# A change to a kernel

A Trainium2 kernel in raw Bass. Each change is traced through the code before it is run; then its result is given, and at the end why.

## The inputs

From the reference program:

~~~python
kernel_name = 'mk_dlrm_tower_d1_rec_r8_7b6c91'
~~~

The reference program's inputs, by name, type and shape:

~~~text
r_dense_features: float32 [512, 128]
ids: int32 [512, 26]
tbl_0: float32 [1250, 128]
tbl_1: float32 [125000, 128]
tbl_2: float32 [1000, 128]
tbl_3: float32 [12500, 128]
tbl_4: float32 [1250, 128]
tbl_5: float32 [1000, 128]
tbl_6: float32 [1250, 128]
tbl_7: float32 [12500, 128]
tbl_8: float32 [1000, 128]
tbl_9: float32 [1250, 128]
tbl_10: float32 [12500, 128]
tbl_11: float32 [12500, 128]
tbl_12: float32 [1250, 128]
tbl_13: float32 [1000, 128]
tbl_14: float32 [1000, 128]
tbl_15: float32 [1250, 128]
tbl_16: float32 [1000, 128]
tbl_17: float32 [1000, 128]
tbl_18: float32 [12500, 128]
tbl_19: float32 [1000, 128]
tbl_20: float32 [12500, 128]
tbl_21: float32 [12500, 128]
tbl_22: float32 [1250, 128]
tbl_23: float32 [12500, 128]
tbl_24: float32 [1250, 128]
tbl_25: float32 [1250, 128]
W_top1: float32 [607, 512]
b_top1: float32 [512]
W_top2: float32 [512, 256]
b_top2: float32 [256]
W_top3: float32 [256, 1]
~~~

## The kernel

This version passes the check below.

~~~python
import numpy as np
import concourse.bass as bass
from concourse import mybir
from contextlib import ExitStack
BATCH, FIELDS, DIM = 512, 26, 128
HID1, HID2 = 512, 256
TABLE_ROWS = [1250, 125000, 1000, 12500, 1250, 1000, 1250, 12500, 1000, 1250, 12500, 12500, 1250,
              1000, 1000, 1250, 1000, 1000, 12500, 1000, 12500, 12500, 1250, 12500, 1250, 1250]
LOOKUPS = 8
LOOKED_UP = [f for f in range(FIELDS) if TABLE_ROWS[f] == min(TABLE_ROWS)][:LOOKUPS]
GATHERED = [f for f in range(FIELDS) if f not in LOOKED_UP]
GATHERS = len(GATHERED)
LOOKUP_CHUNKS = 8
LOOKUP_PARTS = min(TABLE_ROWS) // LOOKUP_CHUNKS
DVE_CHUNKS = 6
ACT_CHUNKS = LOOKUP_CHUNKS - DVE_CHUNKS
TILE = 128
TILES = BATCH // TILE
QUAD = 4
GROUPS = TILE // QUAD
SLOTS = 32
FEATS = FIELDS + 1
RESIDENT = 1 + LOOKUPS
DIAGS = FEATS // 2
UNWRAPPED = FEATS - DIAGS
PER_BANK = 4
ROW_BANKS = (GATHERS + PER_BANK - 1) // PER_BANK
DVE_BANKS = [bank for bank in range(ROW_BANKS) if bank % 3 == 2]
ACT_BANKS = [bank for bank in range(ROW_BANKS) if bank not in DVE_BANKS]
EARLY_BANKS = 2
LATE_BANKS = 3
PLACES = 3
TABLE_BUFFERS = 2
SPLIT_BUFFERS = 3
WARM_UP = 9
GRAM_COLS = QUAD * FEATS
CHUNKS = 4
CHUNK_GROUPS = GROUPS // CHUNKS
PAIR_TILES = 3
PAIR_ROWS = DIAGS * FEATS // PAIR_TILES
def pair_row_order():
    row_of = {}
    row = DIM + FIELDS
    for f in range(FIELDS):
        row_of[(f, FIELDS)] = DIM + f
        for g in range(f + 1, FIELDS):
            row_of[(f, g)] = row
            row += 1
    feature = GATHERED + [FIELDS] + LOOKED_UP
    return np.array([row_of[tuple(sorted((feature[f], feature[(f + k) % FEATS])))]
                     for k in range(1, DIAGS + 1) for f in range(FEATS)])
def dlrm_tower(nc, dense, ids_gathered, ids_looked_up, gathered_tables, lookup_tables, w_pairs, w_dense, b1, w2, b2,
               w3, out):
    fp32 = mybir.dt.float32
    fp32r = mybir.dt.float32r
    i32 = mybir.dt.int32
    ALU = mybir.AluOpType
    ACT = mybir.ActivationFunctionType
    J1, J2 = HID1 // 128, HID2 // 128
    H1, H2 = J1 // 2, J2 // 2
    ctx = ExitStack()
    with ctx:
        def sb(name, shape, dt=fp32):
            return ctx.enter_context(nc.sbuf_tensor(name, shape, dt))
        def pb(name, shape):
            return ctx.enter_context(nc.psum_tensor(name, shape, fp32))
        def sem(name):
            return ctx.enter_context(nc.semaphore(name))
        ids_sb = sb("ids_sb", [128, TILES * GATHERS], i32)
        rows = [sb(f"rows{place}", [128, GATHERS, DIM]) for place in range(PLACES)]
        dense_rows = sb("dense_rows", [128, TILES, DIM])
        lookup_ids = sb("lookup_ids", [128, LOOKUPS, BATCH], i32)
        row_number_i = sb("row_number_i", [128, LOOKUP_CHUNKS], i32)
        row_number = sb("row_number", [128, LOOKUP_CHUNKS])
        minus_row_number = sb("minus_row_number", [128, LOOKUP_CHUNKS])
        distance = [sb(f"distance{i}", [LOOKUP_PARTS, BATCH]) for i in range(ACT_CHUNKS)]
        table = [sb(f"table{i}", [LOOKUP_PARTS, LOOKUP_CHUNKS * DIM]) for i in range(TABLE_BUFFERS)]
        table_high = [sb(f"table_high{i}", [LOOKUP_PARTS, LOOKUP_CHUNKS * DIM], fp32r)
                      for i in range(SPLIT_BUFFERS)]
        table_low = [sb(f"table_low{i}", [LOOKUP_PARTS, LOOKUP_CHUNKS * DIM], fp32r)
                      for i in range(SPLIT_BUFFERS)]
        one_hot = [[sb(f"one_hot{i}_{c}", [LOOKUP_PARTS, BATCH], fp32r) for c in range(LOOKUP_CHUNKS)]
                   for i in range(2)]
        dense_si = sb("dense_si", [128, TILES, QUAD, GROUPS])
        resident = sb("resident", [128, RESIDENT, BATCH])
        feats = sb("feats", [128, GROUPS, QUAD, SLOTS])
        gram = sb("gram", [128, GROUPS, FEATS])
        gram_by_sample = sb("gram_by_sample", [128, FEATS + DIAGS, SLOTS])
        pairs = sb("pairs", [128, DIAGS, FEATS])
        pairs_t = sb("pairs_t", [PAIR_ROWS, PAIR_TILES, TILE])
        h1_t = sb("h1_t", [128, J1, TILE])
        h2_t = sb("h2_t", [128, J2, TILE])
        y_row = sb("y_row", [1, BATCH])
        w_pairs_sb = sb("w_pairs_sb", [PAIR_ROWS, PAIR_TILES, HID1])
        w_dense2_sb = sb("w_dense2_sb", [128, 2, HID1])
        w2_sb = sb("w2_sb", [128, J1, HID2])
        w3_sb = sb("w3_sb", [128, J2])
        b1_sb = sb("b1_sb", [128, J1])
        b2_sb = sb("b2_sb", [128, J2])
        ones = sb("ones", [128, 128])
        ident = sb("ident", [128, 128])
        feats_ps = [pb(f"feats_ps{i}", [128, PER_BANK, TILE]) for i in range(2)]
        gram_ps = [pb(f"gram_ps{i}", [128, 2, 512]) for i in range(2)]
        pairs_ps = pb("pairs_ps", [128, 2, 512])
        early_gram_ps = [gram_ps[0][:, c, :].rearrange("p (n b) -> p n b", n=PER_BANK) for c in range(2)]
        bank_ps = [feats_ps[0], feats_ps[1], early_gram_ps[0], early_gram_ps[1], feats_ps[0]]
        assert ROW_BANKS <= len(bank_ps)
        h1_ps = gram_ps[1][:, :, 0:H1 * TILE].rearrange("p c (j b) -> p c j b", b=TILE)
        h2_ps = pairs_ps[:, :, 3 * TILE:(3 + H2) * TILE].rearrange("p c (j b) -> p c j b", b=TILE)
        y_ps = feats_ps[1][0:1, 0, :]
        lookup_ps = [gram_ps[1][:, c, :] for c in range(2)]
        ids_loaded = sem("ids_loaded")
        lookup_ids_loaded = [sem(f"lookup_ids_loaded{i}") for i in range(3)]
        table_loaded = [sem(f"table_loaded{i}") for i in range(TABLE_BUFFERS)]
        row_number_i_set = sem("row_number_i_set")
        row_number_set = sem("row_number_set")
        table_high_split = sem("table_high_split")
        table_low_split = sem("table_low_split")
        dve_one_hot_set = sem("dve_one_hot_set")
        act_one_hot_set = sem("act_one_hot_set")
        distance_set = sem("distance_set")
        looked_up = sem("looked_up")
        lookup_copied = sem("lookup_copied")
        dense_loaded = sem("dense_loaded")
        weights_loaded = sem("weights_loaded")
        ones_set = sem("ones_set")
        ident_set = sem("ident_set")
        padding_set = sem("padding_set")
        w_dense_summed = sem("w_dense_summed")
        dense_transposed = sem("dense_transposed")
        dense_copied = sem("dense_copied")
        gathered = [[sem(f"gathered{place}_{bank}") for bank in range(ROW_BANKS)] for place in range(PLACES)]
        bank_transposed = sem("bank_transposed")
        act_bank_copied = sem("act_bank_copied")
        dve_bank_copied = sem("dve_bank_copied")
        resident_placed = sem("resident_placed")
        chunk_computed = sem("chunk_computed")
        act_diag_copied = sem("act_diag_copied")
        dve_diag_copied = sem("dve_diag_copied")
        gram_turned = sem("gram_turned")
        act_pairs_packed = sem("act_pairs_packed")
        dve_pairs_packed = sem("dve_pairs_packed")
        pairs_turned = sem("pairs_turned")
        act_pairs_copied = sem("act_pairs_copied")
        dve_pairs_copied = sem("dve_pairs_copied")
        h1_computed = sem("h1_computed")
        act_h1_rectified = sem("act_h1_rectified")
        dve_h1_rectified = sem("dve_h1_rectified")
        h2_computed = sem("h2_computed")
        act_h2_rectified = sem("act_h2_rectified")
        dve_h2_rectified = sem("dve_h2_rectified")
        y_computed = sem("y_computed")
        y_copied = sem("y_copied")
        out_written = sem("out_written")
        WEIGHT_LOADS = 16 * 6
        def slots_of(bank):
            return range(bank * PER_BANK, min((bank + 1) * PER_BANK, GATHERS))
        dense_si_flat = dense_si[:, :, :, :].rearrange("p t s i -> p (t s i)")
        def tile_columns(t):
            return bass.ds(t * TILE, TILE)
        def by_slot(first, count):
            return feats[:, :, :, first:first + count].rearrange("p i s n -> p n (i s)")
        def copy_bank(engine_copy, bank):
            n = len(slots_of(bank))
            return engine_copy(by_slot(bank * PER_BANK, n), bank_ps[bank][:, 0:n, :])
        pairs_flat = pairs[:, :, :].rearrange("p k f -> p (k f)")
        def pair_view(first_f, count):
            base = gram_by_sample[:, 1 + first_f, first_f:first_f + 1]
            return bass.AP(base.tensor, base.offset, [list(base.ap[0]), [SLOTS, DIAGS], [SLOTS + 1, count]])
        def load_lookup_ids(engine, first, end, loaded):
            engine.dma_start(lookup_ids[:, first:end, :].rearrange("p n b -> p (n b)"),
                             ids_looked_up[first * BATCH:end * BATCH].partition_broadcast(128)).then_inc(loaded, 16)
        block = ctx.enter_context(nc.Block())
        @block.sync
        def _(sp):
            sp.dma_start(ids_sb[:, 0:TILES * GATHERS].rearrange("p (t f) -> p t f", t=TILES),
                         ids_gathered.rearrange("(t p) f -> p t f", p=TILE)).then_inc(ids_loaded, 16)
            def load_table(j):
                rows_first = 112 * LOOKUP_CHUNKS
                sp.dma_start(table[j % TABLE_BUFFERS][0:112, :],
                             lookup_tables[j][0:rows_first, :].rearrange("(p c) d -> p (c d)", c=LOOKUP_CHUNKS)
                             ).then_inc(table_loaded[j % TABLE_BUFFERS], 16)
                sp.dma_start(table[j % TABLE_BUFFERS][112:LOOKUP_PARTS, :],
                             lookup_tables[j][rows_first:, :].rearrange("(p c) d -> p (c d)", c=LOOKUP_CHUNKS)
                             ).then_inc(table_loaded[j % TABLE_BUFFERS], 16)
            load_table(0)
            sp.dma_start(dense_rows[:, :, :], dense.rearrange("(t p) d -> p t d", p=TILE)).then_inc(dense_loaded, 16)
            load_lookup_ids(sp, 1, 2, lookup_ids_loaded[1])
            load_table(1)
            load_lookup_ids(sp, 2, LOOKUPS, lookup_ids_loaded[2])
            for j in range(TABLE_BUFFERS, LOOKUPS):
                sp.wait_ge(table_low_split, j - TABLE_BUFFERS + 1)
                load_table(j)
            sp.dma_start(w_pairs_sb[:, :, :],
                         w_pairs.rearrange("(t p) n -> p t n", p=PAIR_ROWS)).then_inc(weights_loaded, 16)
            sp.dma_start(w2_sb[:, :, :], w2.rearrange("(j p) n -> p j n", p=128)).then_inc(weights_loaded, 16)
            sp.dma_start(w_dense2_sb[:, :, :], w_dense.rearrange("(c p) n -> p c n", c=2)).then_inc(weights_loaded, 16)
            with nc.allow_non_contiguous_dma(reason="bias and last-layer vectors, one value per partition"):
                sp.dma_start(b1_sb[:, :], b1.rearrange("(j p) -> p j", p=128)).then_inc(weights_loaded, 16)
                sp.dma_start(b2_sb[:, :], b2.rearrange("(j p) -> p j", p=128)).then_inc(weights_loaded, 16)
                sp.dma_start(w3_sb[:, :], w3.rearrange("(j p) o -> p (j o)", p=128)).then_inc(weights_loaded, 16)
            sp.wait_ge(y_copied, TILES)
            sp.dma_start(out, y_row[:, :]).then_inc(out_written, 16)
            sp.wait_ge(out_written, 16)
        @block.gpsimd
        def _(pool):
            nc.gpsimd.iota(row_number_i[:, :], pattern=[[1, LOOKUP_CHUNKS]], base=0,
                           channel_multiplier=LOOKUP_CHUNKS).then_inc(row_number_i_set, 1)
            nc.gpsimd.memset(ones[:, :], 1.0).then_inc(ones_set, 1)
            pool.wait_ge(ones_set, 1)
            nc.gpsimd.affine_select(out=ident[:, :], in_=ones[:, :], compare_op=ALU.is_equal, fill=0.0, base=0,
                                    pattern=[[-1, 128]], channel_multiplier=1).then_inc(ident_set, 1)
            pool.wait_ge(ids_loaded, 16)
            for t in range(TILES):
                place = min(t, PLACES - 1)
                for bank in range(ROW_BANKS):
                    if t >= PLACES:
                        pool.wait_ge(bank_transposed, (t - 1) * ROW_BANKS + bank + 1)
                        pool.nop(nofuse=True)
                    for slot in slots_of(bank):
                        ids_column = t * GATHERS + slot
                        nc.gpsimd.indirect_dma_start(
                            out=rows[place][:, slot, :], out_offset=None, in_=gathered_tables[slot],
                            in_offset=bass.IndirectOffsetOnAxis(ap=ids_sb[:, ids_column:ids_column + 1], axis=0),
                        ).then_inc(gathered[place][bank], 16)
        @block.tensor
        def _(pe):
            def look_up(j):
                if j >= 2:
                    pe.wait_ge(lookup_copied, j - 1)
                pe.wait_ge(table_high_split, j + 1)
                for c in range(LOOKUP_CHUNKS):
                    if c < DVE_CHUNKS:
                        pe.wait_ge(dve_one_hot_set, j * DVE_CHUNKS + c + 1)
                    else:
                        pe.wait_ge(act_one_hot_set, j * ACT_CHUNKS + c - DVE_CHUNKS + 1)
                    nc.tensor.matmul(lookup_ps[j % 2], table_high[j % SPLIT_BUFFERS][:, c * DIM:(c + 1) * DIM],
                                     one_hot[j % 2][c][:, :], start=(c == 0), stop=False)
                pe.wait_ge(table_low_split, j + 1)
                for c in range(LOOKUP_CHUNKS):
                    last = nc.tensor.matmul(lookup_ps[j % 2], table_low[j % SPLIT_BUFFERS][:, c * DIM:(c + 1) * DIM],
                                            one_hot[j % 2][c][:, :], start=False, stop=(c == LOOKUP_CHUNKS - 1))
                last.then_inc(looked_up, 1)
            def transpose_bank(t, place, bank):
                if bank in (2, 3) and place > 0:
                    pe.wait_ge(act_diag_copied, t * CHUNKS - 1)
                    pe.wait_ge(dve_diag_copied, t * CHUNKS - 1)
                if bank >= 4:
                    pe.wait_ge(act_bank_copied, t * len(ACT_BANKS) + (ACT_BANKS.index(bank - 4) + 1))
                tiles_here = t - (PLACES - 2) if place == PLACES - 1 else 1
                pe.wait_ge(gathered[place][bank], tiles_here * (16 * len(slots_of(bank))))
                for slot in slots_of(bank):
                    last = nc.tensor.transpose(bank_ps[bank][:, slot % PER_BANK, :], rows[place][:, slot, :],
                                               ident[:, :])
                last.then_inc(bank_transposed, 1)
            def second_layer(t):
                pe.wait_ge(act_h1_rectified, t + 1)
                for k in range(J1):
                    if k == H1:
                        pe.wait_ge(dve_h1_rectified, t + 1)
                    for j in range(J2):
                        last = nc.tensor.matmul(h2_ps[:, j // H2, j % H2, :], w2_sb[:, k, j * 128:(j + 1) * 128],
                                                h1_t[:, k, :], start=(k == 0), stop=(k == J1 - 1))
                        if k == J1 - 1 and j % H2 == H2 - 1:
                            last.then_inc(h2_computed, 1)
            def third_layer(t):
                for k in range(J2):
                    if k == 0:
                        pe.wait_ge(act_h2_rectified, t + 1)
                    if k == H2:
                        pe.wait_ge(dve_h2_rectified, t + 1)
                    last = nc.tensor.matmul(y_ps, w3_sb[:, k:k + 1], h2_t[:, k, :], start=(k == 0), stop=(k == J2 - 1))
                last.then_inc(y_computed, 1)
            def interact_and_classify(t, led, followed):
                pe.wait_ge(act_bank_copied, t * len(ACT_BANKS) + len(ACT_BANKS))
                pe.wait_ge(dve_bank_copied, t * len(DVE_BANKS) + len(DVE_BANKS))
                pe.wait_ge(resident_placed, t + 1)
                for chunk in range(CHUNKS):
                    if chunk == 1 and led:
                        pe.wait_ge(act_h1_rectified, t)
                        pe.wait_ge(dve_h1_rectified, t)
                    if chunk >= 2:
                        pe.wait_ge(act_diag_copied, t * CHUNKS + (chunk - 1))
                        pe.wait_ge(dve_diag_copied, t * CHUNKS + (chunk - 1))
                    for q in range(CHUNK_GROUPS):
                        i = chunk * CHUNK_GROUPS + q
                        bank, at = q // PER_BANK, q % PER_BANK
                        last = nc.tensor.matmul(
                            gram_ps[chunk % 2][:, bank, at * GRAM_COLS:(at + 1) * GRAM_COLS].rearrange(
                                "p (s g) -> p s g", s=QUAD),
                            feats[:, i, :, :].rearrange("p s f -> p (s f)"),
                            feats[:, i, :, 0:FEATS], start=True, stop=True)
                    last.then_inc(chunk_computed, 1)
                if followed:
                    for bank in range(EARLY_BANKS):
                        transpose_bank(t + 1, 2 if led else 1, bank)
                if led:
                    second_layer(t - 1)
                pe.wait_ge(weights_loaded, WEIGHT_LOADS)
                pe.wait_ge(w_dense_summed, 1)
                pe.wait_ge(act_diag_copied, t * CHUNKS + CHUNKS)
                pe.wait_ge(dve_diag_copied, t * CHUNKS + CHUNKS)
                for j in range(J1):
                    nc.tensor.matmul(h1_ps[:, j // H1, j % H1, :], w_dense2_sb[:, 0, j * 128:(j + 1) * 128],
                                     dense_si_flat[:, tile_columns(t)], start=(j % H1 == 0), stop=False,
                                     skip_group_check=True)
                if led:
                    pe.wait_ge(act_h2_rectified, t)
                    pe.wait_ge(dve_h2_rectified, t)
                pe.wait_ge(act_pairs_packed, t + 1)
                pe.wait_ge(dve_pairs_packed, t + 1)
                for k in range(PAIR_TILES):
                    last = nc.tensor.transpose(pairs_ps[0:PAIR_ROWS, k // 2, (k % 2) * TILE:(k % 2 + 1) * TILE],
                                               pairs_flat[:, k * PAIR_ROWS:(k + 1) * PAIR_ROWS], ident[:, :])
                    if k % 2 == 1 or k == PAIR_TILES - 1:
                        last.then_inc(pairs_turned, 1)
                if led:
                    if followed:
                        pe.wait_ge(act_bank_copied, (t + 1) * len(ACT_BANKS) + (ACT_BANKS.index(1) + 1))
                    third_layer(t - 1)
                if followed:
                    for bank in range(EARLY_BANKS, LATE_BANKS):
                        transpose_bank(t + 1, 2 if led else 1, bank)
                pe.wait_ge(act_pairs_copied, t + 1)
                for half in range(2):
                    for k in range(PAIR_TILES):
                        if k == PAIR_TILES - 1 and half == 0:
                            pe.wait_ge(dve_pairs_copied, t + 1)
                        for j in range(half * H1, (half + 1) * H1):
                            last = nc.tensor.matmul(h1_ps[:, half, j % H1, :],
                                                    w_pairs_sb[:, k, j * 128:(j + 1) * 128], pairs_t[:, k, :],
                                                    start=False, stop=(k == PAIR_TILES - 1), skip_group_check=True)
                    last.then_inc(h1_computed, 1)
                    if half == 0 and followed:
                        for bank in range(LATE_BANKS, ROW_BANKS):
                            transpose_bank(t + 1, 2 if led else 1, bank)
            pe.wait_ge(ones_set, 1)
            for _ in range(WARM_UP):
                nc.tensor.matmul(y_ps, ones[:, 0:1], ones[:, :], start=True, stop=True)
            pe.wait_ge(ident_set, 1)
            pe.wait_ge(dense_loaded, 16)
            for t in range(TILES):
                last = nc.tensor.transpose(pairs_ps[:, 0, t * TILE:(t + 1) * TILE], dense_rows[:, t, :], ident[:, :])
            last.then_inc(dense_transposed, 1)
            for j in range(LOOKUPS):
                look_up(j)
                if j < ROW_BANKS:
                    transpose_bank(0, 0, j)
            for bank in range(LOOKUPS, ROW_BANKS):
                transpose_bank(0, 0, bank)
            pe.wait_ge(lookup_copied, LOOKUPS)
            pe.wait_ge(dense_copied, 1)
            interact_and_classify(0, False, True)
            with pe.Fori(1, TILES - 1) as t:
                interact_and_classify(t, True, True)
            interact_and_classify(TILES - 1, True, False)
            second_layer(TILES - 1)
            third_layer(TILES - 1)
        def copy_diagonal(engine_copy, chunk, s):
            return engine_copy(
                gram[SLOTS * s:SLOTS * (s + 1), chunk * CHUNK_GROUPS:(chunk + 1) * CHUNK_GROUPS, :].rearrange(
                    "p (c q) g -> p c q g", c=2),
                gram_ps[chunk % 2][SLOTS * s:SLOTS * (s + 1), :, 0:PER_BANK * GRAM_COLS].rearrange(
                    "p c (q s g) -> p c q s g", q=PER_BANK, s=QUAD)[:, :, :, s, :])
        ACT_SAMPLES = 2
        @block.scalar
        def _(act):
            def split_table_high(j):
                act.wait_ge(table_loaded[j % TABLE_BUFFERS], (j // TABLE_BUFFERS + 1) * 32)
                if j >= SPLIT_BUFFERS:
                    act.wait_ge(looked_up, j - SPLIT_BUFFERS + 1)
                nc.scalar.copy(table_high[j % SPLIT_BUFFERS][:, :], table[j % TABLE_BUFFERS][:, :]
                               ).then_inc(table_high_split, 1)
            def copy_lookup(j):
                act.wait_ge(looked_up, j + 1)
                if j == LOOKUPS - 1:
                    act.wait_ge(resident_placed, 1)
                nc.scalar.copy(resident[:, 1 + j, :], lookup_ps[j % 2]).then_inc(lookup_copied, 1)
            def copy_transposed_bank(t, bank):
                act.wait_ge(bank_transposed, t * ROW_BANKS + (bank + 1))
                copy_bank(nc.scalar.copy, bank).then_inc(act_bank_copied, 1)
            def set_one_hot(j):
                if j == 0:
                    act.wait_ge(row_number_set, 1)
                act.wait_ge(lookup_ids_loaded[min(j, 2)], 16)
                if j >= 2:
                    act.wait_ge(looked_up, j - 1)
                if j > 0:
                    act.wait_ge(act_one_hot_set, j * ACT_CHUNKS)
                for n in range(ACT_CHUNKS):
                    c = DVE_CHUNKS + n
                    nc.scalar.activation(distance[n][:, :], lookup_ids[0:LOOKUP_PARTS, j, :], ACT.Abs,
                                         bias=minus_row_number[0:LOOKUP_PARTS, c:c + 1]).then_inc(distance_set, 1)
                for n in range(ACT_CHUNKS):
                    act.wait_ge(distance_set, j * ACT_CHUNKS + n + 1)
                    nc.scalar.activation(one_hot[j % 2][DVE_CHUNKS + n][:, :], distance[n][:, :], ACT.Relu, bias=1.0,
                                         scale=-1.0).then_inc(act_one_hot_set, 1)
            def rectify_second_layer(t):
                act.wait_ge(h2_computed, t * 2 + 1)
                for j in range(H2):
                    last = nc.scalar.activation(h2_t[:, j, :], h2_ps[:, 0, j, :], ACT.Relu, bias=b2_sb[:, j:j + 1])
                last.then_inc(act_h2_rectified, 1)
            def copy_result(t):
                act.wait_ge(y_computed, t + 1)
                nc.scalar.copy(y_row[:, tile_columns(t)].rearrange("p (i s) -> p s i", s=QUAD),
                               y_ps.rearrange("p (s i) -> p s i", s=QUAD)).then_inc(y_copied, 1)
            def interact_and_classify(t, led, followed):
                for chunk in range(CHUNKS):
                    act.wait_ge(chunk_computed, t * CHUNKS + (chunk + 1))
                    for s in range(ACT_SAMPLES):
                        last = copy_diagonal(nc.scalar.copy, chunk, s)
                    last.then_inc(act_diag_copied, 1)
                if followed:
                    for bank in range(EARLY_BANKS):
                        copy_transposed_bank(t + 1, bank)
                act.wait_ge(gram_turned, t * 2 + 1)
                nc.scalar.copy(pairs[:, :, 0:UNWRAPPED], pair_view(0, UNWRAPPED)).then_inc(act_pairs_packed, 1)
                if led:
                    rectify_second_layer(t - 1)
                act.wait_ge(pairs_turned, t * 2 + 1)
                nc.scalar.copy(pairs_t[:, 0:2, :].rearrange("p k b -> p (k b)"),
                               pairs_ps[0:PAIR_ROWS, 0, 0:2 * TILE]).then_inc(act_pairs_copied, 1)
                if led:
                    copy_result(t - 1)
                act.wait_ge(weights_loaded, WEIGHT_LOADS)
                act.wait_ge(h1_computed, t * 2 + 1)
                for j in range(H1):
                    last = nc.scalar.activation(h1_t[:, j, :], h1_ps[:, 0, j, :], ACT.Relu, bias=b1_sb[:, j:j + 1])
                last.then_inc(act_h1_rectified, 1)
                if followed:
                    for bank in ACT_BANKS[EARLY_BANKS:]:
                        copy_transposed_bank(t + 1, bank)
            load_lookup_ids(act, 0, 1, lookup_ids_loaded[0])
            split_table_high(0)
            set_one_hot(0)
            act.wait_ge(dense_transposed, 1)
            nc.scalar.copy(resident[:, 0, :], pairs_ps[:, 0, :])
            nc.scalar.copy(dense_si[:, :, :, :], pairs_ps[:, 0, :].rearrange("p (t i s) -> p t s i", t=TILES, s=QUAD)
                           ).then_inc(dense_copied, 1)
            split_table_high(1)
            for j in range(LOOKUPS):
                if j + 1 < LOOKUPS:
                    set_one_hot(j + 1)
                if j + 2 < LOOKUPS:
                    split_table_high(j + 2)
                copy_lookup(j)
                if j in ACT_BANKS:
                    copy_transposed_bank(0, j)
            interact_and_classify(0, False, True)
            with act.Fori(1, TILES - 1) as t:
                interact_and_classify(t, True, True)
            interact_and_classify(TILES - 1, True, False)
            rectify_second_layer(TILES - 1)
            copy_result(TILES - 1)
        @block.vector
        def _(dve):
            def set_one_hot(j):
                dve.wait_ge(lookup_ids_loaded[min(j, 2)], 16)
                if j >= 2:
                    dve.wait_ge(looked_up, j - 1)
                for c in range(DVE_CHUNKS):
                    nc.vector.tensor_scalar(one_hot[j % 2][c][:, :], lookup_ids[0:LOOKUP_PARTS, j, :],
                                            row_number[0:LOOKUP_PARTS, c:c + 1], None,
                                            ALU.is_equal).then_inc(dve_one_hot_set, 1)
            def split_table_low(j):
                dve.wait_ge(table_high_split, j + 1)
                nc.vector.tensor_tensor(table_low[j % SPLIT_BUFFERS][:, :], table[j % TABLE_BUFFERS][:, :],
                                        table_high[j % SPLIT_BUFFERS][:, :], ALU.subtract).then_inc(table_low_split, 1)
            def copy_transposed_bank(t, bank):
                dve.wait_ge(bank_transposed, t * ROW_BANKS + (bank + 1))
                copy_bank(nc.vector.tensor_copy, bank).then_inc(dve_bank_copied, 1)
            def place_resident(t):
                nc.vector.tensor_copy(by_slot(GATHERS, RESIDENT),
                                      resident[:, :, tile_columns(t)]).then_inc(resident_placed, 1)
            def rectify_second_layer(t):
                dve.wait_ge(h2_computed, t * 2 + 2)
                for j in range(H2, J2):
                    last = nc.vector.tensor_scalar(h2_t[:, j, :], h2_ps[:, 1, j - H2, :], b2_sb[:, j:j + 1], 0.0,
                                                   ALU.add, ALU.max)
                last.then_inc(dve_h2_rectified, 1)
            def interact_and_classify(t, led, followed):
                for chunk in range(CHUNKS):
                    dve.wait_ge(chunk_computed, t * CHUNKS + (chunk + 1))
                    for s in range(ACT_SAMPLES, QUAD):
                        last = copy_diagonal(nc.vector.tensor_copy, chunk, s)
                    last.then_inc(dve_diag_copied, 1)
                dve.wait_ge(act_diag_copied, (t + 1) * CHUNKS)
                dve.wait_ge(dve_diag_copied, (t + 1) * CHUNKS)
                nc.vector.transpose(gram_by_sample[:, 0:FEATS, :],
                                    gram[:, :, :].rearrange("p i g -> p g i")).then_inc(gram_turned, 1)
                nc.vector.transpose(gram_by_sample[:, FEATS:FEATS + DIAGS, :],
                                    gram[:, :, 0:DIAGS].rearrange("p i g -> p g i")).then_inc(gram_turned, 1)
                dve.wait_ge(gram_turned, t * 2 + 2)
                nc.vector.tensor_copy(pairs[:, :, UNWRAPPED:FEATS],
                                      pair_view(UNWRAPPED, FEATS - UNWRAPPED)).then_inc(dve_pairs_packed, 1)
                if led:
                    rectify_second_layer(t - 1)
                dve.wait_ge(pairs_turned, t * 2 + 2)
                nc.vector.tensor_copy(pairs_t[:, 2, :], pairs_ps[0:PAIR_ROWS, 1, 0:TILE]).then_inc(dve_pairs_copied, 1)
                if followed:
                    place_resident(t + 1)
                    for bank in DVE_BANKS:
                        copy_transposed_bank(t + 1, bank)
                dve.wait_ge(h1_computed, t * 2 + 2)
                for j in range(H1, J1):
                    last = nc.vector.tensor_scalar(h1_t[:, j, :], h1_ps[:, 1, j - H1, :], b1_sb[:, j:j + 1], 0.0,
                                                   ALU.add, ALU.max)
                last.then_inc(dve_h1_rectified, 1)
            nc.vector.memset(feats[:, :, :, FEATS:SLOTS], 0.0).then_inc(padding_set, 1)
            dve.wait_ge(row_number_i_set, 1)
            nc.vector.tensor_copy(row_number[:, :], row_number_i[:, :])
            nc.vector.tensor_scalar(minus_row_number[:, :], row_number_i[:, :], -1.0, None,
                                    ALU.mult).then_inc(row_number_set, 1)
            dve.wait_ge(row_number_set, 1)
            set_one_hot(0)
            split_table_low(0)
            for j in range(LOOKUPS):
                if j + 1 < LOOKUPS:
                    set_one_hot(j + 1)
                    split_table_low(j + 1)
                if j in DVE_BANKS:
                    copy_transposed_bank(0, j)
            dve.wait_ge(dense_copied, 1)
            dve.wait_ge(lookup_copied, LOOKUPS - 1)
            nc.vector.tensor_copy(by_slot(GATHERS, RESIDENT - 1), resident[:, 0:RESIDENT - 1, 0:TILE])
            dve.wait_ge(looked_up, LOOKUPS)
            nc.vector.tensor_copy(by_slot(GATHERS + RESIDENT - 1, 1), lookup_ps[(LOOKUPS - 1) % 2][:, 0:TILE]
                                  ).then_inc(resident_placed, 1)
            dve.wait_ge(lookup_copied, LOOKUPS)
            dve.wait_ge(weights_loaded, WEIGHT_LOADS)
            nc.vector.tensor_tensor(w_dense2_sb[:, 0, :], w_dense2_sb[:, 0, :], w_dense2_sb[:, 1, :],
                                    ALU.add).then_inc(w_dense_summed, 1)
            interact_and_classify(0, False, True)
            with dve.Fori(1, TILES - 1) as t:
                interact_and_classify(t, True, True)
            interact_and_classify(TILES - 1, True, False)
            rectify_second_layer(TILES - 1)
def kernel(**inputs):
    import concourse.bacc as bacc
    from concourse.bass_utils import run_bass_kernel_spmd
    ids = np.asarray(inputs["ids"])
    w1 = np.asarray(inputs["W_top1"])
    arrays = {
        "dense": np.ascontiguousarray(inputs["r_dense_features"]),
        "ids_gathered": np.ascontiguousarray(ids[:, GATHERED]),
        "ids_looked_up": np.ascontiguousarray(ids[:, LOOKED_UP].T.reshape(-1)),
        "w_pairs": np.ascontiguousarray(w1[pair_row_order()]),
        "w_dense": np.ascontiguousarray(np.concatenate([w1[:DIM], w1[-DIM:]])),
    }
    tables = [f"tbl_{f}" for f in range(FIELDS)]
    for name in tables + ["b_top1", "W_top2", "b_top2", "W_top3"]:
        arrays[name] = np.ascontiguousarray(inputs[name])
    nc = bacc.Bacc("TRN2", target_bir_lowering=False, num_devices=1)
    ap = {name: nc.dram_tensor("in_" + name, a.shape, mybir.dt.from_np(a.dtype), kind="ExternalInput").ap()
          for name, a in arrays.items()}
    out = nc.dram_tensor("out_y", (BATCH, 1), mybir.dt.float32, kind="ExternalOutput").ap()
    dlrm_tower(nc, ap["dense"], ap["ids_gathered"], ap["ids_looked_up"], [ap[tables[f]] for f in GATHERED],
               [ap[tables[f]] for f in LOOKED_UP], ap["w_pairs"], ap["w_dense"], ap["b_top1"], ap["W_top2"],
               ap["b_top2"], ap["W_top3"], out.rearrange("b o -> o b"))
    r = run_bass_kernel_spmd(nc, [{"in_" + name: a for name, a in arrays.items()}], core_ids=[0])
    return r.results[0]["out_y"]
~~~

## The check

Each version is built for the chip and then run in the instruction-level simulator with its race detector on. The run must end, and the outputs must be finite and agree with the reference within bounds. A version can fail by a data race, a semaphore race, a deadlock, NaN or inf, wrong values, a read of memory that it has not written, or a refusal by the build. The simulator fills memory that was never written with NaN and refuses most reads of bytes that still belong to an earlier tile.

## Change 1, to the kernel above

~~~diff
--- before.py
+++ after.py
@@ -32,7 +32,7 @@
 PLACES = 3
 TABLE_BUFFERS = 2
 SPLIT_BUFFERS = 3
-WARM_UP = 9
+WARM_UP = 18
 GRAM_COLS = QUAD * FEATS
 CHUNKS = 4
 CHUNK_GROUPS = GROUPS // CHUNKS
@@ -99,18 +99,20 @@
         b2_sb = sb("b2_sb", [128, J2])
         ones = sb("ones", [128, 128])
         ident = sb("ident", [128, 128])
-        feats_ps = [pb(f"feats_ps{i}", [128, PER_BANK, TILE]) for i in range(2)]
+        last_bank_ps = pb("last_bank_ps", [128, PER_BANK, TILE])
+        result_ps = pb("result_ps", [128, PER_BANK, TILE])
         gram_ps = [pb(f"gram_ps{i}", [128, 2, 512]) for i in range(2)]
         pairs_ps = pb("pairs_ps", [128, 2, 512])
         early_gram_ps = [gram_ps[0][:, c, :].rearrange("p (n b) -> p n b", n=PER_BANK) for c in range(2)]
-        bank_ps = [feats_ps[0], feats_ps[1], early_gram_ps[0], early_gram_ps[1], feats_ps[0]]
+        early_pairs_ps = [pairs_ps[:, c, :].rearrange("p (n b) -> p n b", n=PER_BANK) for c in range(2)]
+        bank_ps = [early_pairs_ps[0], early_pairs_ps[1], early_gram_ps[0], early_gram_ps[1], last_bank_ps[:, :, :]]
         assert ROW_BANKS <= len(bank_ps)
         h1_ps = gram_ps[1][:, :, 0:H1 * TILE].rearrange("p c (j b) -> p c j b", b=TILE)
-        h2_ps = pairs_ps[:, :, 3 * TILE:(3 + H2) * TILE].rearrange("p c (j b) -> p c j b", b=TILE)
-        y_ps = feats_ps[1][0:1, 0, :]
+        h2_ps = [last_bank_ps[:, 0:H2, :], result_ps[:, 0:H2, :]]
+        y_ps = result_ps[0:1, H2, :]
         lookup_ps = [gram_ps[1][:, c, :] for c in range(2)]
         ids_loaded = sem("ids_loaded")
-        lookup_ids_loaded = [sem(f"lookup_ids_loaded{i}") for i in range(3)]
+        lookup_ids_loaded = [sem(f"lookup_ids_loaded{j}") for j in range(LOOKUPS)]
         table_loaded = [sem(f"table_loaded{i}") for i in range(TABLE_BUFFERS)]
         row_number_i_set = sem("row_number_i_set")
         row_number_set = sem("row_number_set")
@@ -138,6 +140,7 @@
         act_diag_copied = sem("act_diag_copied")
         dve_diag_copied = sem("dve_diag_copied")
         gram_turned = sem("gram_turned")
+        rows_repeated = sem("rows_repeated")
         act_pairs_packed = sem("act_pairs_packed")
         dve_pairs_packed = sem("dve_pairs_packed")
         pairs_turned = sem("pairs_turned")
@@ -167,9 +170,9 @@
         def pair_view(first_f, count):
             base = gram_by_sample[:, 1 + first_f, first_f:first_f + 1]
             return bass.AP(base.tensor, base.offset, [list(base.ap[0]), [SLOTS, DIAGS], [SLOTS + 1, count]])
-        def load_lookup_ids(engine, first, end, loaded):
-            engine.dma_start(lookup_ids[:, first:end, :].rearrange("p n b -> p (n b)"),
-                             ids_looked_up[first * BATCH:end * BATCH].partition_broadcast(128)).then_inc(loaded, 16)
+        def load_lookup_ids(engine, j):
+            engine.dma_start(lookup_ids[:, j, :], ids_looked_up[j * BATCH:(j + 1) * BATCH].partition_broadcast(128)
+                             ).then_inc(lookup_ids_loaded[j], 16)
         block = ctx.enter_context(nc.Block())
         @block.sync
         def _(sp):
@@ -185,12 +188,13 @@
                              ).then_inc(table_loaded[j % TABLE_BUFFERS], 16)
             load_table(0)
             sp.dma_start(dense_rows[:, :, :], dense.rearrange("(t p) d -> p t d", p=TILE)).then_inc(dense_loaded, 16)
-            load_lookup_ids(sp, 1, 2, lookup_ids_loaded[1])
-            load_table(1)
-            load_lookup_ids(sp, 2, LOOKUPS, lookup_ids_loaded[2])
-            for j in range(TABLE_BUFFERS, LOOKUPS):
-                sp.wait_ge(table_low_split, j - TABLE_BUFFERS + 1)
+            load_lookup_ids(sp, 1)
+            for j in range(1, LOOKUPS):
+                if j >= TABLE_BUFFERS:
+                    sp.wait_ge(table_low_split, j - TABLE_BUFFERS + 1)
                 load_table(j)
+                if j + 1 < LOOKUPS:
+                    load_lookup_ids(sp, j + 1)
             sp.dma_start(w_pairs_sb[:, :, :],
                          w_pairs.rearrange("(t p) n -> p t n", p=PAIR_ROWS)).then_inc(weights_loaded, 16)
             sp.dma_start(w2_sb[:, :, :], w2.rearrange("(j p) n -> p j n", p=128)).then_inc(weights_loaded, 16)
@@ -242,11 +246,11 @@
                                             one_hot[j % 2][c][:, :], start=False, stop=(c == LOOKUP_CHUNKS - 1))
                 last.then_inc(looked_up, 1)
             def transpose_bank(t, place, bank):
+                if place == 0 and bank == 0:
+                    pe.wait_ge(dense_copied, 1)
                 if bank in (2, 3) and place > 0:
                     pe.wait_ge(act_diag_copied, t * CHUNKS - 1)
                     pe.wait_ge(dve_diag_copied, t * CHUNKS - 1)
-                if bank >= 4:
-                    pe.wait_ge(act_bank_copied, t * len(ACT_BANKS) + (ACT_BANKS.index(bank - 4) + 1))
                 tiles_here = t - (PLACES - 2) if place == PLACES - 1 else 1
                 pe.wait_ge(gathered[place][bank], tiles_here * (16 * len(slots_of(bank))))
                 for slot in slots_of(bank):
@@ -259,23 +263,30 @@
                     if k == H1:
                         pe.wait_ge(dve_h1_rectified, t + 1)
                     for j in range(J2):
-                        last = nc.tensor.matmul(h2_ps[:, j // H2, j % H2, :], w2_sb[:, k, j * 128:(j + 1) * 128],
+                        last = nc.tensor.matmul(h2_ps[j // H2][:, j % H2, :], w2_sb[:, k, j * 128:(j + 1) * 128],
                                                 h1_t[:, k, :], start=(k == 0), stop=(k == J1 - 1))
                         if k == J1 - 1 and j % H2 == H2 - 1:
                             last.then_inc(h2_computed, 1)
             def third_layer(t):
+                pe.wait_ge(act_h2_rectified, t + 1)
+                pe.wait_ge(dve_h2_rectified, t + 1)
                 for k in range(J2):
-                    if k == 0:
-                        pe.wait_ge(act_h2_rectified, t + 1)
-                    if k == H2:
-                        pe.wait_ge(dve_h2_rectified, t + 1)
                     last = nc.tensor.matmul(y_ps, w3_sb[:, k:k + 1], h2_t[:, k, :], start=(k == 0), stop=(k == J2 - 1))
                 last.then_inc(y_computed, 1)
+            def first_layer_of_dense(t):
+                pe.wait_ge(weights_loaded, WEIGHT_LOADS)
+                pe.wait_ge(w_dense_summed, 1)
+                for j in range(J1):
+                    nc.tensor.matmul(h1_ps[:, j // H1, j % H1, :], w_dense2_sb[:, 0, j * 128:(j + 1) * 128],
+                                     dense_si_flat[:, tile_columns(t)], start=(j % H1 == 0), stop=False,
+                                     skip_group_check=True)
             def interact_and_classify(t, led, followed):
                 pe.wait_ge(act_bank_copied, t * len(ACT_BANKS) + len(ACT_BANKS))
                 pe.wait_ge(dve_bank_copied, t * len(DVE_BANKS) + len(DVE_BANKS))
                 pe.wait_ge(resident_placed, t + 1)
                 for chunk in range(CHUNKS):
+                    if chunk == 1 and not led:
+                        pe.wait_ge(lookup_copied, LOOKUPS)
                     if chunk == 1 and led:
                         pe.wait_ge(act_h1_rectified, t)
                         pe.wait_ge(dve_h1_rectified, t)
@@ -291,35 +302,32 @@
                             feats[:, i, :, :].rearrange("p s f -> p (s f)"),
                             feats[:, i, :, 0:FEATS], start=True, stop=True)
                     last.then_inc(chunk_computed, 1)
-                if followed:
-                    for bank in range(EARLY_BANKS):
+                early_banks = EARLY_BANKS if led else ROW_BANKS - 1
+                late_banks = LATE_BANKS if led else ROW_BANKS - 1
+                if followed:
+                    for bank in range(early_banks):
                         transpose_bank(t + 1, 2 if led else 1, bank)
                 if led:
                     second_layer(t - 1)
-                pe.wait_ge(weights_loaded, WEIGHT_LOADS)
-                pe.wait_ge(w_dense_summed, 1)
                 pe.wait_ge(act_diag_copied, t * CHUNKS + CHUNKS)
                 pe.wait_ge(dve_diag_copied, t * CHUNKS + CHUNKS)
-                for j in range(J1):
-                    nc.tensor.matmul(h1_ps[:, j // H1, j % H1, :], w_dense2_sb[:, 0, j * 128:(j + 1) * 128],
-                                     dense_si_flat[:, tile_columns(t)], start=(j % H1 == 0), stop=False,
-                                     skip_group_check=True)
-                if led:
-                    pe.wait_ge(act_h2_rectified, t)
-                    pe.wait_ge(dve_h2_rectified, t)
+                if followed:
+                    first_layer_of_dense(t)
                 pe.wait_ge(act_pairs_packed, t + 1)
                 pe.wait_ge(dve_pairs_packed, t + 1)
+                if followed:
+                    pe.wait_ge(act_bank_copied, t * len(ACT_BANKS) + (len(ACT_BANKS) + EARLY_BANKS))
                 for k in range(PAIR_TILES):
                     last = nc.tensor.transpose(pairs_ps[0:PAIR_ROWS, k // 2, (k % 2) * TILE:(k % 2 + 1) * TILE],
                                                pairs_flat[:, k * PAIR_ROWS:(k + 1) * PAIR_ROWS], ident[:, :])
                     if k % 2 == 1 or k == PAIR_TILES - 1:
                         last.then_inc(pairs_turned, 1)
+                if not followed:
+                    first_layer_of_dense(t)
                 if led:
-                    if followed:
-                        pe.wait_ge(act_bank_copied, (t + 1) * len(ACT_BANKS) + (ACT_BANKS.index(1) + 1))
                     third_layer(t - 1)
                 if followed:
-                    for bank in range(EARLY_BANKS, LATE_BANKS):
+                    for bank in range(early_banks, late_banks):
                         transpose_bank(t + 1, 2 if led else 1, bank)
                 pe.wait_ge(act_pairs_copied, t + 1)
                 for half in range(2):
@@ -332,7 +340,7 @@
                                                     start=False, stop=(k == PAIR_TILES - 1), skip_group_check=True)
                     last.then_inc(h1_computed, 1)
                     if half == 0 and followed:
-                        for bank in range(LATE_BANKS, ROW_BANKS):
+                        for bank in range(late_banks, ROW_BANKS):
                             transpose_bank(t + 1, 2 if led else 1, bank)
             pe.wait_ge(ones_set, 1)
             for _ in range(WARM_UP):
@@ -348,8 +356,6 @@
                     transpose_bank(0, 0, j)
             for bank in range(LOOKUPS, ROW_BANKS):
                 transpose_bank(0, 0, bank)
-            pe.wait_ge(lookup_copied, LOOKUPS)
-            pe.wait_ge(dense_copied, 1)
             interact_and_classify(0, False, True)
             with pe.Fori(1, TILES - 1) as t:
                 interact_and_classify(t, True, True)
@@ -382,7 +388,7 @@
             def set_one_hot(j):
                 if j == 0:
                     act.wait_ge(row_number_set, 1)
-                act.wait_ge(lookup_ids_loaded[min(j, 2)], 16)
+                act.wait_ge(lookup_ids_loaded[j], 16)
                 if j >= 2:
                     act.wait_ge(looked_up, j - 1)
                 if j > 0:
@@ -398,7 +404,7 @@
             def rectify_second_layer(t):
                 act.wait_ge(h2_computed, t * 2 + 1)
                 for j in range(H2):
-                    last = nc.scalar.activation(h2_t[:, j, :], h2_ps[:, 0, j, :], ACT.Relu, bias=b2_sb[:, j:j + 1])
+                    last = nc.scalar.activation(h2_t[:, j, :], h2_ps[0][:, j, :], ACT.Relu, bias=b2_sb[:, j:j + 1])
                 last.then_inc(act_h2_rectified, 1)
             def copy_result(t):
                 act.wait_ge(y_computed, t + 1)
@@ -411,10 +417,14 @@
                         last = copy_diagonal(nc.scalar.copy, chunk, s)
                     last.then_inc(act_diag_copied, 1)
                 if followed:
-                    for bank in range(EARLY_BANKS):
-                        copy_transposed_bank(t + 1, bank)
+                    copy_transposed_bank(t + 1, 0)
                 act.wait_ge(gram_turned, t * 2 + 1)
+                nc.scalar.copy(gram_by_sample[:, FEATS:FEATS + DIAGS, 0:FEATS], gram_by_sample[:, 0:DIAGS, 0:FEATS]
+                               ).then_inc(rows_repeated, 1)
+                act.wait_ge(gram_turned, t * 2 + 2)
                 nc.scalar.copy(pairs[:, :, 0:UNWRAPPED], pair_view(0, UNWRAPPED)).then_inc(act_pairs_packed, 1)
+                if followed:
+                    copy_transposed_bank(t + 1, 1)
                 if led:
                     rectify_second_layer(t - 1)
                 act.wait_ge(pairs_turned, t * 2 + 1)
@@ -430,7 +440,7 @@
                 if followed:
                     for bank in ACT_BANKS[EARLY_BANKS:]:
                         copy_transposed_bank(t + 1, bank)
-            load_lookup_ids(act, 0, 1, lookup_ids_loaded[0])
+            load_lookup_ids(act, 0)
             split_table_high(0)
             set_one_hot(0)
             act.wait_ge(dense_transposed, 1)
@@ -455,7 +465,7 @@
         @block.vector
         def _(dve):
             def set_one_hot(j):
-                dve.wait_ge(lookup_ids_loaded[min(j, 2)], 16)
+                dve.wait_ge(lookup_ids_loaded[j], 16)
                 if j >= 2:
                     dve.wait_ge(looked_up, j - 1)
                 for c in range(DVE_CHUNKS):
@@ -475,7 +485,7 @@
             def rectify_second_layer(t):
                 dve.wait_ge(h2_computed, t * 2 + 2)
                 for j in range(H2, J2):
-                    last = nc.vector.tensor_scalar(h2_t[:, j, :], h2_ps[:, 1, j - H2, :], b2_sb[:, j:j + 1], 0.0,
+                    last = nc.vector.tensor_scalar(h2_t[:, j, :], h2_ps[1][:, j - H2, :], b2_sb[:, j:j + 1], 0.0,
                                                    ALU.add, ALU.max)
                 last.then_inc(dve_h2_rectified, 1)
             def interact_and_classify(t, led, followed):
@@ -486,11 +496,11 @@
                     last.then_inc(dve_diag_copied, 1)
                 dve.wait_ge(act_diag_copied, (t + 1) * CHUNKS)
                 dve.wait_ge(dve_diag_copied, (t + 1) * CHUNKS)
-                nc.vector.transpose(gram_by_sample[:, 0:FEATS, :],
-                                    gram[:, :, :].rearrange("p i g -> p g i")).then_inc(gram_turned, 1)
-                nc.vector.transpose(gram_by_sample[:, FEATS:FEATS + DIAGS, :],
-                                    gram[:, :, 0:DIAGS].rearrange("p i g -> p g i")).then_inc(gram_turned, 1)
+                for first, end in ((0, DIAGS), (DIAGS, FEATS)):
+                    nc.vector.transpose(gram_by_sample[:, first:end, :],
+                                        gram[:, :, first:end].rearrange("p i g -> p g i")).then_inc(gram_turned, 1)
                 dve.wait_ge(gram_turned, t * 2 + 2)
+                dve.wait_ge(rows_repeated, t + 1)
                 nc.vector.tensor_copy(pairs[:, :, UNWRAPPED:FEATS],
                                       pair_view(UNWRAPPED, FEATS - UNWRAPPED)).then_inc(dve_pairs_packed, 1)
                 if led:
~~~

### Trace

1. The hunks in order.
 - `WARM_UP` 9 to 18: matmuls into `y_ps`.
 - PSUM map: `last_bank_ps`, `result_ps` replace `feats_ps`; banks 0 and 1 move to `pairs_ps`; `h2_ps` and `y_ps` move.
 - `lookup_ids_loaded` grows from 3 to 8 semaphores; `rows_repeated` is new.
 - `load_lookup_ids` takes one `j`; SP interleaves these with `load_table`.
 - PE: `transpose_bank` gains a `dense_copied` wait and loses an `act_bank_copied` wait; `second_layer` and `third_layer` are re-addressed; `first_layer_of_dense` is factored out; tile 0 transposes four banks early; several waits move or go.
 - ACT: copies rows 0..12 of `gram_by_sample` to 27..39; bank 1 is copied after the pairs.
 - DVE: transposes rows 0..12 and 13..26, then waits for `rows_repeated`.

2. Constants. Eight tables have 1000 rows, so GATHERS = 18, ROW_BANKS = 5, DVE_BANKS = [2], ACT_BANKS = [0,1,3,4]. J1 = 4, J2 = 2, H1 = 2, H2 = 1. FEATS = 27, DIAGS = 13, UNWRAPPED = 14. PSUM: 1 + 1 + 4 + 2 = 8 banks, exactly the space. Semaphores rise by 6 and stay far below the 256 on the core, of which some are reserved. SBUF is unchanged.

3. Does `second_layer` let one group clear another's bits? With H2 = 1, j = 0 is in `last_bank_ps` and j = 1 in `result_ps`, one open group per bank. `y_ps` is `result_ps[0:1, 1, :]`, beside h2's columns 0:128, and its `start=True` comes after h2's last matmul. The Trainium skill's PSUM page puts the clearing at bank × quadrant, so order matters here, and the order is sequential. Closed.

4. Can PE write `y_ps` while DVE reads h2 in the same bank? `third_layer` now begins with `pe.wait_ge(act_h2_rectified, t + 1)` and `pe.wait_ge(dve_h2_rectified, t + 1)`, both before the first y matmul. In the other direction, `second_layer(t-1)` writes `result_ps` after ACT read y(t-2). `copy_result(t-2)` runs in ACT's trip t-1, before `act_h1_rectified` reaches t, and PE waits for t at chunk 1 and again in `second_layer`. For the tail, `second_layer(3)` waits for 4, after `copy_result(2)`. Closed.

5. `last_bank_ps`. `transpose_bank(t+1, .., 4)` follows `third_layer(t-1)`, which waited for ACT's h2 read. `second_layer(t-1)` overwrites bank 4 of tile t after `act_bank_copied >= 4t+4`. For t = 0 the same wait for 4 precedes tile 1's bank 4. The removed `bank >= 4` wait guarded the old sharing with bank 0, which is gone.

6. `pairs_ps` in the prologue. The dense transposes fill bank 0 of it; ACT reads it twice, the second copy incrementing `dense_copied`, with ACT's queue strict FIFO. `transpose_bank(0,0,0)` waits for `dense_copied` 1. Could that deadlock? ACT needs `dense_transposed`, issued earlier on PE, plus `set_one_hot(0)`, which needs nothing from PE. It also orders `dense_si` before `first_layer_of_dense`. No cycle.

7. `pairs_ps` in the loop. At t = 0 PE transposes banks 0..3 of tile 1; tile 0's copies are covered by `act_bank_copied >= 4`. Pair transposes then wait for `t*4 + 6` = 6, meaning tile 1's banks 0 and 1 are copied. At t = 1 the value is 10 and at t = 2 it is 14. At t = 3 there are no early banks, and tile 3's copies are covered by 16 at the start. Next writes: `transpose_bank(t+2, 2, 0/1)` follow `act_pairs_copied >= t+1` and `dve_pairs_copied >= t+1`, both awaited in trip t before h1 ends. Closed.

8. Does the wait for 4t+6 form a cycle? ACT copies bank 1 after its pairs copy and before `rectify_second_layer`. It needs `bank_transposed` (t+1)*5+2, issued right after the chunks, and `gram_turned` 2t+2, which needs only diagonal copies. It needs no `pairs_turned`. No cycle.

9. `gram_ps[0]` at t = 0: banks 2 and 3 of tile 1 wait for diagonal counts t*4-1 = 3 with t = 1, so chunks 0, 1 and 2 are read, and chunk 2 is the last in `gram_ps[0]`. Tile 2 waits for 7 and tile 3 for 11. DVE copies bank 2 later, and chunk 0 of the next tile waits on `dve_bank_copied`. The increments stay in bank order 0..4, so `bank_transposed` values for ACT, DVE and GpSimd still name the right bank.

10. `gram_ps[1]`: is the moved `lookup_copied` wait late? Chunk 0 writes `gram_ps[0]`, while ACT's `copy_lookup(7)` reads bank 1 of `gram_ps[1]`. Chunk 1, the first writer there, waits for `lookup_copied` 8. DVE's own read of it precedes `resident_placed` 1. For h1, both versions of the call follow the waits for all four diagonals; at t = 3 only the pair transposes come in between, in other banks.

11. Removed wait for h2 rectified before the pair transposes: h2 is no longer in `pairs_ps`. The removed wait for ACT's bank 1 before `third_layer` guarded `feats_ps[1]`, gone too.

12. `gram_by_sample`. DVE writes rows 0..12 (count 2t+1), then 13..26 (2t+2). ACT at 2t+1 reads rows 0..12, columns 0..26, and writes rows 27..39, disjoint from the running second transpose. ACT's `pair_view(0, 14)` reaches row 1+12+13 = 26, so it never reads its own fresh rows, and it waits for 2t+2. DVE's `pair_view(14, 13)` spans rows 15 to 39, columns 14..26; it waits for both `gram_turned` 2t+2 and `rows_repeated` t+1. Row 27+r equals row r, matching f+k modulo 27. Columns 27..31 of the repeated rows are never read.

13. Overwrites in the next tile: DVE's transposes of t+1 wait for `act_diag_copied` 4(t+2), after ACT's pairs copy of t in its FIFO. ACT's write of rows 27..39 at t+1 follows `gram_turned` 2t+3, itself after PE waited for `dve_pairs_packed` t+1. Closed both ways.

14. Loads. SP issues ids(m) in trip j = m-1 after `table_low_split >= m-2`. DVE reaches `set_one_hot(m)` having done m low splits, and ACT's needs are weaker than those of table m+1. For m = 7, six tables in, the wait is 5 against 7 done. Each id row has its own semaphore at 16. The output `lookup_ids[:, j, :]` is [128, 512] against a 512-value broadcast. `table_loaded` counts keep their old ordering.

15. Operands: the new ACT copy is SBUF to SBUF on all 128 partitions, [128, 13, 27] both sides. DVE transposes have 32-wide blocks, with 13 and 14 of them. The extra warm-up only writes `result_ps`, and later groups there start with `start=True`.

16. Weighing: no fault is found. The riskiest new access is the pair transposes over row banks 0 and 1 in `pairs_ps`, closed by `pe.wait_ge(act_bank_copied, t * len(ACT_BANKS) + (len(ACT_BANKS) + EARLY_BANKS))`; next is DVE's read of repeated rows, closed by `dve.wait_ge(rows_repeated, t + 1)`. The forecast is a pass.

Verdict before the run: it passes the check (chance of passing: 91 in 100).

### Result

The version passed the check.

## Why change 1 passed

A near version failed with a data race:

~~~text
PsumBankConflict: PSUM bank conflict (core 0): PE WRITE(result_ps) and the earlier DVE READ(result_ps) both use PSUM bank 1, partitions 0-31, and nothing orders them: the earlier instruction is DVE instruction #91 and engine PE is only synchronized with DVE instructions through #90.
[cut]
~~~

From that version to this one:

~~~diff
--- before.py
+++ after.py
@@ -269,9 +269,7 @@
                             last.then_inc(h2_computed, 1)
             def third_layer(t):
+                pe.wait_ge(act_h2_rectified, t + 1)
+                pe.wait_ge(dve_h2_rectified, t + 1)
                 for k in range(J2):
-                    if k == 0:
-                        pe.wait_ge(act_h2_rectified, t + 1)
-                    if k == H2:
-                        pe.wait_ge(dve_h2_rectified, t + 1)
                     last = nc.tensor.matmul(y_ps, w3_sb[:, k:k + 1], h2_t[:, k, :], start=(k == 0), stop=(k == J2 - 1))
                 last.then_inc(y_computed, 1)
~~~

The likeliest break is the new sharing of `result_ps`. The change puts the second half of h2 in `result_ps[:, 0:H2, :]` and the third-layer result in `result_ps[0:1, H2, :]`, different columns of one PSUM bank. Both use partitions 0-31 in part. DVE reads the h2 half in `rectify_second_layer`, while PE writes `y_ps` in `third_layer`.

What keeps them apart is `pe.wait_ge(dve_h2_rectified, t + 1)` placed before the loop. The DVE increment sits on the instruction that reads h2, so no y matmul starts before that read has completed.

In the near version this wait stood under `if k == H2`, and H2 = 1. The matmul for k = 0 had only ACT's wait, which covers `h2_ps[0]` in `last_bank_ps`. Its write to `y_ps` could meet DVE's read. The message says this: "PE WRITE(result_ps)" and "DVE READ(result_ps)" share "PSUM bank 1, partitions 0-31", with PE synchronized only through DVE #90, not #91. The message ties no line to #91, but the only DVE instruction that reads `result_ps` is the one in `rectify_second_layer`.

The old wait protected the data in `h2_t`; the shared bank needs more. The rule is in the message, and the PSUM page of the Trainium skill agrees: guard by bank × quadrant, even at disjoint columns. A chip run is not run.

The trace in hindsight. The forecast was right. Step 4 decided it: it asked whether PE can write `y_ps` while DVE reads h2 in the same bank, and closed it with both waits "before the first y matmul"; in the near version DVE's wait came only before the second, at k = 1. Step 16 ranked other accesses as riskier, though their waits hold on recount.

Step 14 is loose in two places, harmlessly. "SP issues ids(m) in trip j = m-1" is false for m = 1, whose load is issued before the loop. "six tables in" holds for m = 7 at the wait for 5, but the ids load itself follows `load_table(6)`, when seven tables, 0 to 6, have been issued.

The pass bears out, for the simulator, the PSUM handovers of steps 5 to 11, the row repetition of steps 12 and 13 and the absence of a cycle in steps 6 and 8. The near run confirms only the `third_layer` wait; removing the others is not run.

To carry over. When a PSUM remap puts a matmul output in a bank that another engine still reads, check that the wait for that read precedes the first matmul into the bank, even where columns differ and the data is needed only by a later matmul.
